# A change to a kernel

A Trainium2 kernel in raw Bass. Each change is traced through the code before it is run; then its result is given, and at the end why.

## The kernel

This version passes the check below. Parts that the changes do not touch are left out, as marked.

~~~python
from contextlib import ExitStack, contextmanager
import numpy as np
import concourse.bass as bass
import concourse.mybir as mybir
F32 = mybir.dt.float32
BF16 = mybir.dt.bfloat16
I32 = mybir.dt.int32
U16 = mybir.dt.uint16
ALU = mybir.AluOpType
ACT = mybir.ActivationFunctionType
AX = mybir.AxisListType.X
P = 128
# ... lines 13 to 18 left out
SLOTS = 8
# ... lines 20 to 24 left out
def cdiv(a, b):
    return -(-a // b)
class Chain:
    def __init__(self, eng, sem, base=0):
        self.eng, self.sem, self.base, self.n = eng, sem, base, 0
# ... lines 30 to 44 left out
def led(eng, n, body):
    body(0, True)
    if n > 1:
        with eng.Fori(1, n, 1) as i:
            body(i, False)
def gate(eng, g, sem, value):
    eng.wait_ge(sem, value)
    eng.sem_inc(g.passed[eng.engine], 1)
# ... lines 53 to 62 left out
    used = []
    def sem(name):
        used.append(g.nc.alloc_semaphore(name))
        return used[-1]
    with ExitStack() as scope, g.nc.Block() as block:
        g.shared, g.block, g.scope, outer, g.sem = True, block, scope, g.sem, sem
        yield
    g.shared, g.sem = False, outer
# ... lines 71 to 76 left out
    g.ones = g.sb("ones", [P, 256])
# ... lines 78 to 115 left out
    ctx = g.scope
    def sb(name, shape, dt=F32):
        return ctx.enter_context(nc.sbuf_tensor(f"{tag}_{name}", shape, dt))
# ... lines 119 to 128 left out
    tiles = (digits - 1) // per_tile if per_tile else 1
# ... lines 130 to 137 left out
    loaded = g.sem(f"{tag}_loaded")
# ... lines 139 to 147 left out
    padded = g.sem(f"{tag}_padded")
# ... lines 149 to 219 left out
        ch.step(dve.scalar_tensor_tensor(out=t0[:, :], in0=t1[:, :], scalar=float(out_chunks), in1=t0[:, :],
                                         op0=ALU.mult, op1=ALU.add))
# ... lines 222 to 252 left out
    ctx = g.scope
    at = ctx.enter_context(g.nc.sbuf_tensor(f"{tag}_at", [P, SLOTS], I32))
    what = ctx.enter_context(g.nc.sbuf_tensor(f"{tag}_what", [P, SLOTS], I32))
    staged = g.sem(f"{tag}_staged")
# ... lines 257 to 306 left out
    rows = edges // e.raw_chunks
    assert rows * e.raw_chunks == edges and rows <= P
    ctx = g.scope
    def sb(name):
        return ctx.enter_context(nc.sbuf_tensor(f"{e.tag}_{name}", [P, e.raw_chunks], I32))
    s, d, t = sb("src"), sb("dst"), sb("typ")
    blank = g.sem(f"{e.tag}_blank")
    loaded = g.sem(f"{e.tag}_in")
    chain = g.sem(f"{e.tag}_pack")
# ... lines 316 to 319 left out
        for to, of in ((s, src), (d, dst), (t, etype)):
# ... lines 321 to 339 left out
    ctx = g.scope
    def sb(name):
        return ctx.enter_context(nc.sbuf_tensor(f"{e.tag}_{name}", [P, e.raw_chunks], I32))
    s, d = sb("src"), sb("dst")
    blank = g.sem(f"{e.tag}_blank")
    loaded = g.sem(f"{e.tag}_in")
    looped = g.sem(f"{e.tag}_looped")
    chain = g.sem(f"{e.tag}_pack")
# ... lines 348 to 351 left out
        for to, k in ((s, 0), (d, 1)):
# ... lines 353 to 372 left out
    used = (edges + g.tiles * (P - 1)) // P
# ... lines 374 to 382 left out
    nodes, dim = ins["x"].shape
    g = Program()
    g.shared = False
    g.nc, g.nodes, g.dim, g.tiles = nc, nodes, dim, cdiv(nodes, P)
    with ExitStack() as ctx:
        g.sb = lambda name, shape, dt=F32: ctx.enter_context(nc.sbuf_tensor(name, shape, dt))
        g.sem = lambda name: ctx.enter_context(nc.semaphore(name))
# ... lines 390 to 392 left out
        hgt = make_graph(g, "hgt", ins["src"].shape[0], 400, True)
# ... lines 394 to 408 left out
    ctx = g.scope
    def sb(name):
        return ctx.enter_context(nc.sbuf_tensor(f"{e.tag}_{name}", [P, n], I32))
    w, before, after, dst, t0 = sb("w"), sb("before"), sb("after"), sb("dsts"), sb("dt0")
    far = ctx.enter_context(nc.sbuf_tensor(f"{e.tag}_far", [P, n], F32))
    blank = g.sem(f"{e.tag}_edge_blank")
    loaded = g.sem(f"{e.tag}_edge_loaded")
    chain = g.sem(f"{e.tag}_derive")
# ... lines 417 to 453 left out
    loaded = g.sem("x_loaded")
# ... lines 455 to 467 left out
    tiles = g.tiles
    ctx = g.scope
    def sb(name, shape):
        return ctx.enter_context(nc.sbuf_tensor(f"{tag}_{name}", shape, F32))
# ... lines 472 to 474 left out
    chain = g.sem(f"{tag}_chain")
    var_ready = g.sem(f"{tag}_var_ready")
    std_ready = g.sem(f"{tag}_std_ready")
    done = g.sem(f"{tag}_done")
# ... lines 479 to 490 left out
        ch.step(dve.scalar_tensor_tensor(out=diff[:, :, :], in0=diff[:, :, :], scalar=0.25,
                                         in1=diff[:, :, :], op0=ALU.mult, op1=ALU.mult))
        ch.step(dve.scalar_tensor_tensor(out=var[:, :, :], in0=var[:, :, :], scalar=1.0 / g.dim,
                                         in1=diff[:, :, :], op0=ALU.mult, op1=ALU.add))
# ... lines 495 to 511 left out
    ctx = g.scope
    kind = ctx.enter_context(nc.sbuf_tensor("kind", [P, g.tiles], I32))
    blank, loaded, made = g.sem("kind_blank"), g.sem("kind_loaded"), g.sem("kind_made")
    shape = [P, g.tiles, types]
# ... lines 516 to 535 left out
    types, dim, _ = ins["L0_gnn_Wk"].shape
    rels, heads, dk, _ = ins["L0_gnn_rel_att"].shape
    halves = dim // P
    hh = heads // halves
    wide = 3 * dim
    ctx = g.scope
    def sb(name, shape, dt=F32):
        return ctx.enter_context(nc.sbuf_tensor(f"hp_{name}", shape, dt))
    def psum(name, shape):
        return ctx.enter_context(nc.psum_tensor(f"hp_{name}", shape, F32))
    w = sb("w", [P, types, halves, wide])
    bias = sb("bias", [types, wide])
# ... lines 548 to 565 left out
    steps = 2 * halves * 2
# ... lines 567 to 686 left out
def gather_rows(pool, g, chunks, sources, staged, used, stage_base=0, used_base=0):
# ... lines 688 to 710 left out
    ctx = g.scope
# ... lines 712 to 715 left out
    hot_made, turned, copied, found = (g.sem(f"{tag}_{k}") for k in ("hot_made", "turned", "copied", "found"))
# ... lines 717 to 726 left out
    def copy(act, c, k, first):
        act.wait_ge(turned, c + 1)
        if not (first and k < deep):
            act.wait_ge(found, c + (1 - deep))
        act.copy(hot_t[:, k % deep, :], p_hot[:, k % 2, 0:P]).then_inc(copied, 1)
# ... lines 732 to 747 left out
    ctx = g.scope
# ... lines 749 to 751 left out
    staged, used, scored = g.sem("hs_staged"), g.sem("hs_used"), g.sem("hs_scored")
    got = [g.sem(f"hs_got{b}") for b in range(SLOTS)]
    make_hot, turn, copy, find, found, p_rows = dst_rows(g, "hq", e, q, g.dim)
    loops = e.chunks // SLOTS
# ... lines 756 to 798 left out
def segment_softmax(g, e, att, tiny):
# ... lines 800 to 802 left out
    groups = e.chunks // pieces
    length = groups * P
    tag = f"{e.tag}_sm"
    ctx = g.scope
    def sb(name, shape):
        return ctx.enter_context(nc.sbuf_tensor(f"{tag}_{name}", shape, F32))
    turned = sb("turned", [P, 3, groups, P])
# ... lines 810 to 815 left out
    rows = sb("rows", [1, 2 * P])
# ... lines 817 to 833 left out
    def _(dve):
# ... lines 835 to 847 left out
        def scan_pieces(data0, data1, op0, op1, least, neutral, back):
# ... lines 849 to 867 left out
            of = row_scan[:, :].rearrange("o (h c) -> o h c", h=heads)
# ... lines 869 to 912 left out
    def _(pe):
        def turn_body(i, first):
# ... lines 915 to 917 left out
            for n in range(3):
                mm = pe.transpose(p_turn[:, n, :], stage[:, n, :], g.ident[:, :])
            mm.then_inc(s["turn_done"], 1)
        led(pe, groups, turn_body)
        for r in range(1, rounds + 1):
            back = r % 2 == 0
# ... lines 924 to 938 left out
def hgt_sum(g, e, v_table, att, sums):
# ... lines 940 to 942 left out
    wide = g.dim + 1
    ctx = g.scope
    def sb(name, shape, dt=F32):
        return ctx.enter_context(nc.sbuf_tensor(f"ha_{name}", shape, dt))
# ... lines 947 to 952 left out
    staged, used, hot_made, counted = g.sem("ha_staged"), g.sem("ha_used"), g.sem("ha_hot"), g.sem("ha_counted")
    summed, added, begun = g.sem("ha_summed"), g.sem("ha_added"), g.sem("ha_begun")
# ... lines 955 to 962 left out
    def _(dve):
# ... lines 964 to 966 left out
        def add_batch(c, first):
            at = load_tiles(g, mybir.EngineType.DVE, e, c)
            for b in range(HALF):
# ... lines 970 to 972 left out
                to = sums[:, bass.ds(at[b], 1), :]
# ... lines 974 to 1009 left out
def hgt_update(g, ins, sums, y, type_hot, nodes_x):
    nc = g.nc
    types, dim, _ = ins["L0_gnn_Wa"].shape
    halves = dim // P
    ctx = g.scope
    def sb(name, shape, dt=F32):
        return ctx.enter_context(nc.sbuf_tensor(f"hu_{name}", shape, dt))
    w = sb("w", [P, types, halves, dim])
    bias = sb("bias", [types, dim])
# ... lines 1019 to 1033 left out
    shape = [P, g.tiles, types]
# ... lines 1035 to 1084 left out
    def _(pe):
        pe.wait_ge(s["loaded"], 16 * (types + 2))
        def body(t, first):
# ... lines 1088 to 1098 left out
            for k in range(types):
                for h in range(halves):
                    mm = pe.matmul(p_out[:, 0, 0:dim], xt[:, k * halves + h, :], w[:, k, h, :],
# ... lines 1102 to 1105 left out
def turn_nodes(g, tag, src, turned, weight, bias, product):
    nc = g.nc
    halves = g.dim // P
    n = weight.shape[1] if weight is not None else 0
    ctx = g.scope
    def sb(name, shape):
        return ctx.enter_context(nc.sbuf_tensor(f"{tag}_{name}", shape, F32))
    stage = sb("stage", [P, g.dim])
    now = sb("now", [P, halves, P])
# ... lines 1115 to 1117 left out
    if n:
        w = sb("w", [P, halves, n])
        b_row = sb("b_row", [1, n])
        p_prod = ctx.enter_context(nc.psum_tensor(f"{tag}_p_prod", [P, 1, 512], F32))
# ... lines 1122 to 1162 left out
    def _(pe):
        if n:
            pe.wait_ge(s["loaded"], 32)
        def body(t, first):
# ... lines 1167 to 1172 left out
            for h in range(halves):
                mm = pe.transpose(p_now[:, h, :], stage[:, h * P:(h + 1) * P], g.ident[:, :])
            mm.then_inc(s["turn_done"], 1)
            if n:
# ... lines 1177 to 1180 left out
                for h in range(halves):
                    mm = pe.matmul(p_prod[:, 0, 0:n], now[:, h, :], w[:, h, :], start=False,
# ... lines 1183 to 1186 left out
def top2_gates(g, tag, scores, gates):
    nc = g.nc
    n = scores.shape[2]
    shape = [P, g.tiles, n]
    ctx = g.scope
    def sb(name, width=n):
        return ctx.enter_context(nc.sbuf_tensor(f"{tag}_{name}", [P, g.tiles, width], F32))
    rest, is_top, pick = sb("rest"), sb("is_top"), [sb("pick0"), sb("pick1")]
    top, which = [sb("top0", 1), sb("top1", 1)], sb("which", 1)
    gap, ratio, first_w, second_w = sb("gap", 1), sb("ratio", 1), sb("first_w", 1), sb("second_w", 1)
    chain, gap_ready, ratio_ready = g.sem(f"{tag}_chain"), g.sem(f"{tag}_gap"), g.sem(f"{tag}_ratio")
    block = g.block
    @block.vector
    def _(dve):
        ch = Chain(dve, chain)
        count = g.count_f[:, 0:n].unsqueeze(1).to_broadcast(shape)
        of = scores
        for k in range(2):
# ... lines 1205 to 1212 left out
            if k == 0:
                ch.step(dve.scalar_tensor_tensor(out=rest[:, :, :], in0=pick[0][:, :, :], scalar=-BIG,
                                                 in1=scores[:, :, :], op0=ALU.mult, op1=ALU.add))
                of = rest
# ... lines 1217 to 1230 left out
def experts(g, tag, turned, gates, nodes_x, w1, b1, w2, b2, ln_g, ln_b):
    nc = g.nc
    count, dim, hidden = w1.shape
    halves, parts = dim // P, hidden // P
    span = 5
    groups = g.tiles // span
    wide = span * P
    cut = wide // 2
    assert groups * span == g.tiles and count % 2 == 0
    ctx = g.scope
    def sb(name, shape):
        return ctx.enter_context(nc.sbuf_tensor(f"{tag}_{name}", shape, F32))
    w1_sb, w2_sb = sb("w1", [P, 2, halves, hidden]), sb("w2", [P, 2, parts, dim])
    b1_sb, b2_sb = sb("b1", [P, 2, parts]), sb("b2", [1, 2, dim])
# ... lines 1245 to 1247 left out
    p_hid = ctx.enter_context(nc.psum_tensor(f"{tag}_p_hid", [P, 2, 2, 512], F32))
    p_out = ctx.enter_context(nc.psum_tensor(f"{tag}_p_out", [P, 2, 512], F32))
    names = ("norm_loaded", "xe_ready", "hid_done", "hid_ready", "out_done", "added")
    s = {k: g.sem(f"{tag}_{k}") for k in names}
    loaded = [g.sem(f"{tag}_loaded{k}") for k in range(2)]
# ... lines 1253 to 1262 left out
    def _(sp):
        if ln_g is not None:
            with nc.allow_non_contiguous_dma("a number per partition"):
# ... lines 1266 to 1268 left out
        def pair(i, first):
            for b in range(2):
                x = i * 2 + b
                if not first:
                    sp.wait_ge(s["added"], x * g.tiles - g.tiles)
# ... lines 1274 to 1278 left out
                with nc.allow_non_contiguous_dma("a number per partition"):
                    sp.dma_start(b1_sb[:, b, :], b1[one].rearrange("o (m p) -> p (o m)", p=P)).then_inc(
                        loaded[b], 16)
                sp.dma_start(b2_sb[:, b, :], b2[one]).then_inc(loaded[b], 16)
        led(sp, count // 2, pair)
    @block.vector
    def _(dve):
        if ln_g is not None:
            dve.wait_ge(s["norm_loaded"], 32)
        def body(n, gr, b, i, first):
            if ln_g is not None:
                if not first:
                    dve.wait_ge(s["hid_done"], n * parts)
                for h in range(halves):
                    at = bass.ds((i * 2 + b) * halves + h, 1)
                    dve.tensor_scalar(xe[:, h, :], turned[:, h, bass.ds(gr * wide, wide)], norm[:, 0, at],
                                      norm[:, 1, at], ALU.mult, ALU.add).then_inc(s["xe_ready"], 1)
            for j in range(span):
                t = gr * span + j
                dve.wait_ge(s["out_done"], n * span + (j + 1))
                if not (first and j == 0):
                    dve.wait_ge(s["added"], n * span + j)
                x_row = nodes_x[:, bass.ds(t, 1), :]
                dve.scalar_tensor_tensor(out=x_row, in0=p_out[:, j % 2:j % 2 + 1, 0:dim],
                                         scalar=gate_flat[:, bass.ds(t * count + (i * 2 + b), 1)],
                                         in1=x_row, op0=ALU.mult, op1=ALU.add).then_inc(s["added"], 1)
        each_group(dve, body)
        dve.wait_ge(s["added"], count * g.tiles)
    @block.scalar
    def _(act):
        def body(n, gr, b, i, first):
            for m in range(parts):
                act.wait_ge(s["hid_done"], n * parts + (m + 1))
                if m == 0 and not first:
                    act.wait_ge(s["out_done"], n * span)
                act.activation(hid[:, m, :].rearrange("p (k c) -> p k c", k=2), p_hid[:, m % 2, :, 0:cut],
                               ACT.Gelu, bias=b1_sb[:, b, m:m + 1]).then_inc(s["hid_ready"], 1)
        each_group(act, body)
    @block.tensor
    def _(pe):
        def body(n, gr, b, i, first):
# ... lines 1320 to 1322 left out
            for m in range(parts):
                if not (first and m < 2):
                    pe.wait_ge(s["hid_ready"], n * parts + (m - 1))
                for k in range(2):
                    for h in range(halves):
                        if ln_g is not None:
                            x = xe[:, h, k * cut:(k + 1) * cut]
                        else:
                            x = turned[:, h, bass.ds(gr * wide + k * cut, cut)]
                        mm = pe.matmul(p_hid[:, m % 2, k, 0:cut], w1_sb[:, b, h, m * P:(m + 1) * P], x,
                                       start=h == 0, stop=h == halves - 1)
                mm.then_inc(s["hid_done"], 1)
            for j in range(span):
                if j == 0:
                    pe.wait_ge(s["hid_ready"], n * parts + parts)
                if not (first and j < 2):
                    pe.wait_ge(s["added"], n * span + max(j - 1, 0))
                out = p_out[:, j % 2, 0:dim]
                pe.matmul(out, g.ones[0:1, 0:P], b2_sb[:, b, :], start=True, stop=False)
                for m in range(parts):
                    mm = pe.matmul(out, hid[:, m, j * P:(j + 1) * P], w2_sb[:, b, m, :], start=False,
                                   stop=m == parts - 1)
# ... lines 1345 to 1351 stand in the diff
    groups = tiles // span
# ... lines 1353 to 1411 stand in the diff
    @block.tensor
    def _(pe):
        pe.wait_ge(s["loaded"], 16 * 8)
        for r in range(blocks // per_round):
            for h in range(halves):
# ... lines 1417 to 1447 stand in the diff
                c = step * e.chunks + i * SLOTS + b
                if b % HALF == 0:
                    pe.wait_ge(s["hot_made"], step * (2 * loops) + i * 2 + (b // HALF + 1))
                pe.wait_ge(got[b], step * (loops * 16) + i * 16 + 16)
                if not (first and b < 2):
                    pe.wait_ge(s["added"], c - 1)
                for h in range(halves):
# ... lines 1455 to 1531 stand in the diff
            if not first:
                dve.wait_ge(s["added"], c)
            to = message[:, :, bass.ds(tile * P, P)]
            dve.tensor_tensor(to, to, p_msg[:, b, 0:halves * P].rearrange("p (h n) -> p h n", h=halves),
                              ALU.add).then_inc(s["added"], 1)
        def add_batch(i_c, first, step):
            at = load_tiles(g, mybir.EngineType.DVE, e, i_c)
            for b in range(HALF):
                add(i_c + b, at[b], b % 2, first and b == 0, step)
        def sum_edges(i, first, step):
            for h in range(2):
                i_c = i * SLOTS + h * HALF
                if not first:
                    dve.wait_ge(s["used"], step * e.chunks + (i_c - HALF))
# ... lines 1546 to 1581 stand in the diff
    halves = g.dim // P
    ctx = g.scope
    stage = ctx.enter_context(nc.sbuf_tensor(f"{tag}_stage", [P, halves, P], F32))
    p_back = ctx.enter_context(nc.psum_tensor(f"{tag}_p_back", [P, 1, 512], F32))
    staged, turn_done, added = g.sem(f"{tag}_staged"), g.sem(f"{tag}_turn_done"), g.sem(f"{tag}_added")
    block = g.block
    @block.vector
    def _(dve):
        def body(t, first):
            if not first:
                dve.wait_ge(turn_done, t)
            dve.tensor_scalar(stage[:, :, :], turned[:, :, bass.ds(t * P, P)], 1.0, None,
                              ALU.mult).then_inc(staged, 1)
            dve.wait_ge(turn_done, t + 1)
            row = nodes_x[:, bass.ds(t, 1), :]
            dve.tensor_tensor(row, row, p_back[:, :, 0:g.dim], ALU.add).then_inc(added, 1)
        led(dve, g.tiles, body)
        dve.wait_ge(added, g.tiles)
    @block.tensor
    def _(pe):
        def body(t, first):
            pe.wait_ge(staged, t + 1)
            if not first:
                pe.wait_ge(added, t)
            for h in range(halves):
                mm = pe.transpose(p_back[:, 0, h * P:(h + 1) * P], stage[:, h, :], g.ident[:, :])
            mm.then_inc(turn_done, 1)
        led(pe, g.tiles, body)
@phase
def gat_tables(g, ins, feats, src_table, to_row):
    nc = g.nc
    heads, per = ins["L1_ffn_att_src"].shape
    n = heads * per
    ctx = g.scope
    def sb(name, shape):
        return ctx.enter_context(nc.sbuf_tensor(f"gt_{name}", shape, F32))
# ... lines 1618 to 1620 left out
    loaded, chain, stored = g.sem("gt_loaded"), g.sem("gt_chain"), g.sem("gt_stored")
# ... lines 1622 to 1624 left out
    def _(sp):
        for k, v in enumerate((ins["L1_ffn_att_src"], ins["L1_ffn_att_dst"])):
            sp.dma_start(a[:, k, :], v.rearrange("(o h) x -> o (h x)", o=1).to_broadcast([P, n])).then_inc(
                loaded, 16)
        sp.wait_ge(ready, 1)
        sp.dma_start(src_table.rearrange("(t p) d -> p t d", p=P), from_row[:, :, :]).then_inc(stored, 16)
        sp.wait_ge(stored, 16)
    @block.vector
    def _(dve):
        ch = Chain(dve, chain)
        dve.wait_ge(loaded, 32)
        ch.step(dve.tensor_copy(from_row[:, :, 0:n], feats[:, :, :]))
        for k, to in enumerate((from_row[:, :, n:n + heads], to_row[:, :, :])):
            ch.step(dve.tensor_tensor(prod[:, :, :], feats[:, :, :],
                                      a[:, k, :].unsqueeze(1).to_broadcast([P, g.tiles, n]), ALU.mult))
            ch.step(dve.tensor_reduce(to, prod[:, :, :].rearrange("p t (h x) -> p t h x", h=heads), AX,
                                      ALU.add))
        dve.sem_inc(ready, 1)
@phase
def gat_scores(g, e, src_table, to_row, edge_feats, att):
# ... lines 1645 to 1647 left out
    ctx = g.scope
    def sb(name, shape, dt=F32):
        return ctx.enter_context(nc.sbuf_tensor(f"gs_{name}", shape, dt))
    from_rows = sb("from_rows", [P, SLOTS, n + heads])
    from_ids = sb("from_ids", [P, SLOTS], I32)
    both = sb("both", [P, SLOTS, heads])
    staged, used, kept, scored = g.sem("gs_staged"), g.sem("gs_used"), g.sem("gs_kept"), g.sem("gs_scored")
    got_from = [g.sem(f"gs_from{b}") for b in range(SLOTS)]
    make_hot, turn, copy, find, found, p_rows = dst_rows(g, "gd", e, to_row, heads)
    loops = e.chunks // SLOTS
    block = g.block
    @block.gpsimd
    def _(pool):
        led(pool, loops, gather_rows(pool, g, e.chunks, [(e.src_row, from_ids, src_table, from_rows, got_from)],
                                     staged, kept))
    @block.vector
    def _(dve):
        def body(i, first, last):
            for b in range(SLOTS):
# ... lines 1667 to 1672 left out
                dve.tensor_tensor(both[:, b, :], from_rows[:, b, n:n + heads], p_rows[:, b % 2, 0:heads],
                                  ALU.add).then_inc(used, 1)
                if b % HALF == HALF - 1:
                    slots = slice(b + 1 - HALF, b + 1)
                    at = bass.ds(i * SLOTS + (b + 1 - HALF), HALF)
# ... lines 1678 to 1702 left out
def gat_sum(g, e, edge_feats, att, sums):
# ... lines 1704 to 1706 left out
    ctx = g.scope
    hot = ctx.enter_context(nc.sbuf_tensor("gu_hot", [P, SLOTS, P], F32))
    p_sum = ctx.enter_context(nc.psum_tensor("gu_p_sum", [P, SLOTS, 512], F32))
    weighed, hot_made, summed, added = g.sem("gu_weighed"), g.sem("gu_hot_made"), g.sem("gu_summed"), g.sem("gu_added")
    block = g.block
    @block.vector
    def _(dve):
# ... lines 1714 to 1718 left out
        def add_batch(c, h, first):
            at = load_tiles(g, mybir.EngineType.DVE, e, c)
            for b in range(HALF):
# ... lines 1722 to 1724 left out
                to = sums[:, bass.ds(at[b], 1), :]
                bank = h * HALF + b
# ... lines 1727 to 1752 left out
def gat_router(g, ins, sums, scores):
    nc = g.nc
    heads, per = ins["L1_ffn_att_src"].shape
    n = heads * per
    shape = [P, g.tiles, n]
    ctx = g.scope
    def sb(name, s):
        return ctx.enter_context(nc.sbuf_tensor(f"gr_{name}", s, F32))
# ... lines 1761 to 1763 left out
    loaded, chain, var_ready, std_ready = (g.sem(f"gr_{k}") for k in ("loaded", "chain", "var", "std_ready"))
# ... lines 1765 to 1797 left out
def store_nodes(g, nodes_x, out):
    nc = g.nc
    whole = g.nodes // P
    stored = g.sem("out_stored")
    block = g.block
    @block.sync
    def _(sp):
        sp.dma_start(out[0:whole * P, :].rearrange("(t p) d -> p t d", p=P), nodes_x[:, 0:whole, :]).then_inc(
            stored, 16)
        sp.dma_start(out[whole * P:g.nodes, :], nodes_x[0:g.nodes - whole * P, whole, :]).then_inc(stored, 16)
        sp.wait_ge(stored, 32)
def build_rest(g, ins, out, hgt, gat):
    nc = g.nc
    padded = g.tiles * P
    halves = g.dim // P
    rels, heads = ins["L0_gnn_rel_pri"].shape
    types = ins["L0_gnn_skip"].shape[0]
    def table(name, shape):
        return nc.dram_tensor(name, shape, F32).ap()
    k_table, v_table = table("k_table", [rels * padded, g.dim]), table("v_table", [rels * padded, g.dim])
    h_table = table("h_table", [padded, g.dim])
    n_gat = ins["L1_ffn_W_gat"].shape[1]
    gat_heads = ins["L1_ffn_att_src"].shape[0]
    src_table = table("src_table", [padded, n_gat + gat_heads])
    node_shape = [P, g.tiles, g.dim]
    x = g.sb("nodes", node_shape)
    def scoped(own, name, shape):
        return own.enter_context(nc.sbuf_tensor(name, shape, F32))
    edge_memory(g, hgt)
    edge_memory(g, gat)
    with ExitStack() as own:
        for e in (hgt, gat):
            e.packed, e.words, e.place = (
                own.enter_context(nc.sbuf_tensor(f"{e.tag}_{name}", [P, e.raw_chunks], I32))
# ... lines 1832 to 1835 left out
        with together(g):
            load_nodes(g, ins["x"], x)
            load_types(g, ins["node_type_4"], type_hot)
            pack_typed(g, hgt, ins["src"], ins["dst"], ins["edge_type_8"])
            pack_looped(g, gat, ins["L1_ffn_edge_index"])
        rank_edges(g, hgt, 0)
        with together(g):
            scatter_edges(g, hgt, 0)
            rank_edges(g, gat, 0)
            layernorm(g, "ln0", x, y)
        with together(g):
            scatter_edges(g, gat, 0)
            rank_edges(g, hgt, 1)
        with together(g):
            scatter_edges(g, hgt, 1)
# ... lines 1851 to 1854 left out
        derive_edges(g, hgt)
        att = scoped(own, "att0", [P, hgt.chunks, heads])
        hgt_scores(g, hgt, q, k_table, att)
        segment_softmax(g, hgt, att, 0.0)
        sums = scoped(own, "sums0", [P, g.tiles, g.dim + 1])
        hgt_sum(g, hgt, v_table, att, sums)
        hgt_update(g, ins, sums, y, type_hot, x)
    with ExitStack() as own:
        count = ins["L0_ffn_Wr"].shape[1]
        gates = scoped(own, "gates0", [P, g.tiles, count])
        turned = scoped(own, "turned0", [P, halves, padded])
        with ExitStack() as inner:
            y = scoped(inner, "y1", node_shape)
            logits = scoped(inner, "logits0", [P, g.tiles, count])
            layernorm(g, "ln1", x, y)
            turn_nodes(g, "ro", y, None, ins["L0_ffn_Wr"], ins["L0_ffn_br"], logits)
            top2_gates(g, "g0", logits, gates)
            layernorm(g, "ln2", y, y)
            turn_nodes(g, "t0", y, turned, None, None, None)
        experts(g, "e0", turned, gates, x, ins["L0_ffn_W1"], ins["L0_ffn_b1"], ins["L0_ffn_W2"], ins["L0_ffn_b2"],
                ins["L0_ffn_ln_g"], ins["L0_ffn_ln_b"])
    with ExitStack() as own:
        state = scoped(own, "state", [P, halves, padded])
        with ExitStack() as inner:
# ... lines 1879 to 1885 stand in the diff
        turned = scoped(own, "turned1", [P, halves, padded])
        count = ins["L1_ffn_W1"].shape[0]
        gates = scoped(own, "gates1", [P, g.tiles, count])
        to_row = scoped(own, "to_row", [P, g.tiles, gat_heads])
        with ExitStack() as inner:
            y = scoped(inner, "y3", node_shape)
            feats = scoped(inner, "feats", [P, g.tiles, n_gat])
            layernorm(g, "ln4", x, y)
            turn_nodes(g, "t2", y, turned, ins["L1_ffn_W_gat"], None, feats)
            gat_tables(g, ins, feats, src_table, to_row)
        with ExitStack() as inner:
            att = scoped(inner, "att1", [P, gat.chunks, gat_heads])
            edge_feats = scoped(inner, "edge_feats", [P, gat.chunks, n_gat])
            sums = scoped(inner, "sums1", [P, g.tiles, n_gat])
            scores = scoped(inner, "scores", [P, g.tiles, count])
            gat_scores(g, gat, src_table, to_row, edge_feats, att)
            segment_softmax(g, gat, att, 1e-16)
            gat_sum(g, gat, edge_feats, att, sums)
            gat_router(g, ins, sums, scores)
            top2_gates(g, "g1", scores, gates)
        experts(g, "e1", turned, gates, x, ins["L1_ffn_W1"], ins["L1_ffn_b1"], ins["L1_ffn_W2"], ins["L1_ffn_b2"], None, None)
    store_nodes(g, x, out)
_INS = ['x', 'src', 'dst', 'edge_type_8', 'node_type_4', 'L0_gnn_Wk', 'L0_gnn_bk', 'L0_gnn_Wq', 'L0_gnn_bq',
        'L0_gnn_Wv', 'L0_gnn_bv', 'L0_gnn_Wa', 'L0_gnn_ba', 'L0_gnn_rel_att', 'L0_gnn_rel_msg', 'L0_gnn_rel_pri',
        'L0_gnn_skip', 'L0_ffn_Wr', 'L0_ffn_br', 'L0_ffn_ln_g', 'L0_ffn_ln_b', 'L0_ffn_W1', 'L0_ffn_b1',
        'L0_ffn_W2', 'L0_ffn_b2', 'L1_gnn_W1', 'L1_gnn_b1', 'L1_gnn_W2', 'L1_gnn_b2', 'L1_gnn_W_ih',
# ... lines 1912 to 1915 left out
def kernel(**inputs):
# ... lines 1917 to 1921 left out
    arrays, ins, outs = {}, {}, []
    for name in _INS:
        a = _np.ascontiguousarray(inputs[name])
        arrays[f"in_{name}_dram"] = a
        ins[name] = nc.dram_tensor(f"in_{name}_dram", a.shape, _mybir.dt.from_np(a.dtype), kind="ExternalInput").ap()
    for i, (shape, dtype) in enumerate(_OUTS):
        dt = _mybir.dt.from_np(_np.dtype(dtype))
        outs.append(nc.dram_tensor(f"out_{i}_dram", shape, dt, kind="ExternalOutput").ap())
    build(nc, ins, outs[0])
# ... lines 1931 to 1933 left out
~~~

## The check

Each version is built for the chip and then run in the instruction-level simulator with its race detector on. The run must end, and the outputs must be finite and agree with the reference within bounds. A version can fail by a data race, a semaphore race, a deadlock, NaN or inf, wrong values, a read of memory that it has not written, or a refusal by the build. The simulator fills memory that was never written with NaN and refuses most reads of bytes that still belong to an earlier tile.

## Change 1, to the kernel above

~~~diff
--- before.py
+++ after.py
@@ -1345,7 +1345,7 @@
                 mm.then_inc(s["out_done"], 1)
         each_group(pe, body)
 @phase
-def gated_graph(g, ins, e, state, steps, h_table):
+def gated_graph(g, ins, e, state, steps, h_table, nodes_x, x_saved):
     nc = g.nc
     dim, halves, tiles = g.dim, g.dim // P, g.tiles
     span = 5
@@ -1353,59 +1353,73 @@
     wide = span * P
     cut = wide // 2
     ends = 2 * groups
+    units = ends * halves
+    outs = 3 * halves
+    part = 400
+    parts = tiles * P // part
     loops = e.chunks // SLOTS
+    extra = loops - parts * outs
+    assert parts * part == tiles * P and extra >= 0
     mats = ((ins["L1_gnn_W1"], 1), (ins["L1_gnn_W2"], 1), (ins["L1_gnn_W_ih"], 3), (ins["L1_gnn_W_hh"], 3))
     blocks = sum(m for _, m in mats) * halves
     W1, W2, WI, WH = 0, dim, 2 * dim, 5 * dim
     ctx = g.scope
     def sb(name, shape, dt=F32):
         return ctx.enter_context(nc.sbuf_tensor(f"gg_{name}", shape, dt))
-    def psum(name, shape):
-        return ctx.enter_context(nc.psum_tensor(f"gg_{name}", shape, F32))
-    plain = sb("plain", [P, blocks, dim])
     w = sb("w", [P, halves, blocks * P])
     b1 = sb("b1", [P, halves])
-    b2 = sb("b2", [1, dim])
-    b_in, b_state = sb("b_in", [P, 3 * halves]), sb("b_state", [P, 3 * halves])
-    b_both = sb("b_both", [P, 3 * halves])
-    message = sb("message", [P, halves, tiles * P])
-    rows = sb("rows", [P, SLOTS, dim])
+    b2 = sb("b2", [P, dim])
+    b_in, b_state = sb("b_in", [P, outs]), sb("b_state", [P, outs])
+    b_both = sb("b_both", [P, outs])
+    from_state = sb("from_state", [P, outs, tiles * P])
     row_ids = sb("row_ids", [P, SLOTS], I32)
     hot = sb("hot", [P, SLOTS, P])
-    mid = sb("mid", [P, halves, wide])
-    h_out = sb("h_out", [P, span, dim])
-    gate_r, gate_z = sb("gate_r", [P, halves, cut]), sb("gate_z", [P, halves, cut])
-    fresh, move = sb("fresh", [P, halves, cut]), sb("move", [P, halves, cut])
-    p_big = psum("p_big", [P, 4, 512])
-    p_h = psum("p_h", [P, 2, 512])
-    p_msg = psum("p_msg", [P, 2, 512])
-    names = ("loaded", "turned", "turn_read", "summed_bias", "mid_done", "mid_ready", "h_done", "h_ready",
-             "h_stored", "staged", "used", "hot_made", "summed", "added", "cleared", "gru_done", "gates_made",
-             "reset_made", "fresh_made", "chain", "updated", "new_made")
+    mid = sb("mid", [P, 2, halves, wide])
+    shared = sb("shared", [P, 2 * span, dim])
+    rows = shared[:, 0:SLOTS, :]
+    gates = sb("gates", [P, 2, 2, cut])
+    fresh, move = sb("fresh", [P, 2, cut]), sb("move", [P, 2, cut])
+    p_all = ctx.enter_context(nc.psum_tensor("gg_p_all", [P, 6, 512], F32))
+    p_msg = ctx.enter_context(nc.psum_tensor("gg_p_msg", [P, 2, 512], F32))
+    in_x = nodes_x[:, :, :].rearrange("p t d -> p (t d)")
+    message = in_x.rearrange("p (h n) -> p h n", h=halves)
+    plain = nodes_x[:, 0:blocks, :]
+    names = ("saved", "loaded", "turned", "turn_read", "summed_bias", "mid_done", "mid_ready", "h_done", "h_ready",
+             "h_stored", "staged", "used", "hot_made", "added", "cleared", "state_done", "state_ready", "gru_done",
+             "gates_summed", "gates_made", "reset_made", "fresh_made", "chain", "updated", "restored")
     s = {k: g.sem(f"gg_{k}") for k in names}
     got = [g.sem(f"gg_got{b}") for b in range(SLOTS)]
     per_round = 4
     block = g.block
     @block.sync
     def _(sp):
+        sp.dma_start(x_saved.rearrange("(t p) d -> p t d", p=P), nodes_x[:, :, :]).then_inc(s["saved"], 16)
+        sp.wait_ge(s["saved"], 16)
         at = 0
-        for m, parts in mats:
-            sp.dma_start(plain[:, at:at + parts * halves, :], m.rearrange("(o p) i -> p o i", p=P)).then_inc(
+        for m, n in mats:
+            sp.dma_start(plain[:, at:at + n * halves, :], m.rearrange("(o p) i -> p o i", p=P)).then_inc(
                 s["loaded"], 16)
-            at += parts * halves
+            at += n * halves
         with nc.allow_non_contiguous_dma("a number per partition"):
             for to, of in ((b1, ins["L1_gnn_b1"]), (b_in, ins["L1_gnn_b_ih"]), (b_state, ins["L1_gnn_b_hh"])):
                 sp.dma_start(to[:, :], of.rearrange("(o p) -> p o", p=P)).then_inc(s["loaded"], 16)
-        sp.dma_start(b2[:, :], ins["L1_gnn_b2"].rearrange("(o n) -> o n", o=1)).then_inc(s["loaded"], 16)
+        sp.dma_start(b2[:, :], ins["L1_gnn_b2"].rearrange("(o n) -> o n", o=1).to_broadcast([P, dim])).then_inc(
+            s["loaded"], 16)
         with sp.Fori(0, steps, 1) as step:
-            with sp.Fori(0, groups, 1) as gr:
-                sp.wait_ge(s["h_ready"], step * tiles + gr * span + span)
-                sp.dma_start(h_table.rearrange("(n p) d -> p n d", p=P)[:, bass.ds(gr * span, span), :],
-                             h_out[:, :, :]).then_inc(s["h_stored"], 16)
+            for gr in range(groups):
+                sp.wait_ge(s["h_ready"], step * tiles + (gr + 1) * span)
+                sp.dma_start(h_table.rearrange("(n p) d -> p n d", p=P)[:, gr * span:(gr + 1) * span, :],
+                             shared[:, gr % 2 * span:(gr % 2 + 1) * span, :]).then_inc(s["h_stored"], 16)
         sp.wait_ge(s["h_stored"], steps * groups * 16)
+        sp.wait_ge(s["updated"], steps * units + units)
+        sp.dma_start(nodes_x[:, :, :], x_saved.rearrange("(t p) d -> p t d", p=P)).then_inc(s["restored"], 16)
+        sp.wait_ge(s["restored"], 16)
     @block.gpsimd
     def _(pool):
+        pool.wait_ge(s["turn_read"], blocks // per_round * halves)
         with pool.Fori(0, steps, 1) as step:
+            gate(pool, g, s["updated"], step * units + units)
+            pool.memset(in_x, 0.0).then_inc(s["cleared"], 1)
             gate(pool, g, s["h_stored"], step * (groups * 16) + groups * 16)
             led(pool, loops, gather_rows(pool, g, e.chunks, [(e.src_row, row_ids, h_table, rows, got)],
                                          s["staged"], s["used"], step * (2 * loops), step * e.chunks))
@@ -1417,31 +1431,30 @@
                 if r or h:
                     pe.wait_ge(s["turn_read"], r * halves + h)
                 for k in range(per_round):
-                    mm = pe.transpose(p_big[:, 0, k * P:(k + 1) * P],
+                    mm = pe.transpose(p_all[:, 0, k * P:(k + 1) * P],
                                       plain[:, r * per_round + k, h * P:(h + 1) * P], g.ident[:, :])
                 mm.then_inc(s["turned"], 1)
         pe.wait_ge(s["turn_read"], blocks // per_round * halves)
-        def mid_out(m):
-            return p_big[:, 2 * m:2 * m + 2, 0:cut]
-        def nodes_to_h(gr, first, step):
-            n = step * groups + gr
+        def to_mid(gr, step):
+            pe.wait_ge(s["updated"], step * units + (2 * gr + 2) * halves)
             for m in range(halves):
-                if not first:
-                    pe.wait_ge(s["mid_ready"], (n - 1) * halves + (m + 1))
+                if gr:
+                    pe.wait_ge(s["mid_ready"], step * (groups * halves) + ((gr - 1) * halves + m + 1))
                 for k in range(2):
+                    at = gr * wide + k * cut
                     for h in range(halves):
-                        mm = pe.matmul(p_big[:, 2 * m + k, 0:cut], w[:, h, W1 + m * P:W1 + (m + 1) * P],
-                                       state[:, h, bass.ds(gr * wide + k * cut, cut)], start=h == 0,
-                                       stop=h == halves - 1)
+                        mm = pe.matmul(p_all[:, 2 * m + k, 0:cut], w[:, h, W1 + m * P:W1 + (m + 1) * P],
+                                       state[:, h, at:at + cut], start=h == 0, stop=h == halves - 1)
                 mm.then_inc(s["mid_done"], 1)
-            pe.wait_ge(s["mid_ready"], n * halves + halves)
+        def to_h(gr, step):
+            pe.wait_ge(s["mid_ready"], step * (groups * halves) + (gr + 1) * halves)
             for j in range(span):
-                if not (first and j < 2):
-                    pe.wait_ge(s["h_ready"], n * span + max(j - 1, 0))
-                pe.matmul(p_h[:, j % 2, 0:dim], g.ones[0:1, 0:P], b2[:, :], start=True, stop=False)
+                n = gr * span + j
+                if n >= 2:
+                    pe.wait_ge(s["h_ready"], step * tiles + (n - 1))
                 for h in range(halves):
-                    mm = pe.matmul(p_h[:, j % 2, 0:dim], mid[:, h, j * P:(j + 1) * P],
-                                   w[:, h, W2:W2 + dim], start=False, stop=h == halves - 1)
+                    mm = pe.matmul(p_all[:, 4 + n % 2, 0:dim], mid[:, gr % 2, h, j * P:(j + 1) * P],
+                                   w[:, h, W2:W2 + dim], start=h == 0, stop=h == halves - 1)
                 mm.then_inc(s["h_done"], 1)
         def sum_edges(i, first, step):
             for b in range(SLOTS):
@@ -1455,77 +1468,89 @@
                     mm = pe.matmul(p_msg[:, b % 2, h * P:(h + 1) * P], rows[:, b, h * P:(h + 1) * P],
                                    hot[:, b, :], start=True, stop=True)
                 mm.then_inc(s["used"], 1)
+        def of_state(n, m, first, step):
+            if not first:
+                pe.wait_ge(s["state_ready"], step * (parts * outs) + n * outs + (m + 1 - outs))
+            for h in range(halves):
+                mm = pe.matmul(p_all[:, m, 0:part], w[:, h, WH + m * P:WH + (m + 1) * P],
+                               state[:, h, bass.ds(n * part, part)], start=h == 0, stop=h == halves - 1)
+            mm.then_inc(s["state_done"], 1)
         def gru(n, first, step):
-            q = step * ends + n
-            now = bass.ds(n * cut, cut)
             for k in range(halves):
-                if not (first and k == 0):
-                    pe.wait_ge(s["gates_made"], (q * halves + k) * 2)
-                    pe.wait_ge(s["reset_made"], (q * halves + k) * 2)
-                for bank, col, both in ((0, 0, True), (1, dim, True)):
+                if not first:
+                    pe.wait_ge(s["reset_made"], step * (2 * units) + n * (2 * halves) + (2 * k - 1))
+                for i in range(3):
+                    col = WI + i * dim + k * P
                     for h in range(halves):
-                        pe.matmul(p_big[:, bank, 0:cut], w[:, h, WI + col + k * P:WI + col + (k + 1) * P],
-                                  message[:, h, now], start=h == 0, stop=False)
-                    for h in range(halves):
-                        pe.matmul(p_big[:, bank, 0:cut], w[:, h, WH + col + k * P:WH + col + (k + 1) * P],
-                                  state[:, h, now], start=False, stop=h == halves - 1)
-                col = 2 * dim + k * P
-                for bank, of, first_col in ((2, message, WI), (3, state, WH)):
-                    for h in range(halves):
-                        mm = pe.matmul(p_big[:, bank, 0:cut], w[:, h, first_col + col:first_col + col + P],
-                                       of[:, h, now], start=h == 0, stop=h == halves - 1)
+                        mm = pe.matmul(p_all[:, 3 * k + i, 0:cut], w[:, h, col:col + P],
+                                       message[:, h, bass.ds(n * cut, cut)], start=h == 0, stop=h == halves - 1)
                 mm.then_inc(s["gru_done"], 1)
         with pe.Fori(0, steps, 1) as step:
-            pe.wait_ge(s["updated"], step * (ends * halves) + 1)
-            led(pe, groups, lambda gr, first: nodes_to_h(gr, first, step))
-            led(pe, loops, lambda i, first: sum_edges(i, first, step))
+            pe.wait_ge(s["reset_made"], step * (2 * units) + 1)
+            to_mid(0, step)
+            for gr in range(groups):
+                if gr + 1 < groups:
+                    to_mid(gr + 1, step)
+                to_h(gr, step)
+            pe.wait_ge(s["h_ready"], step * tiles + tiles)
+            def beside(n, first):
+                for m in range(outs):
+                    of_state(n, m, first, step)
+                    sum_edges(n * outs + m, first and m == 0, step)
+            led(pe, parts, beside)
+            if extra:
+                with pe.Fori(0, extra, 1) as i:
+                    sum_edges(i + parts * outs, False, step)
             pe.wait_ge(s["added"], step * e.chunks + e.chunks)
+            pe.wait_ge(s["state_ready"], step * (parts * outs) + parts * outs)
             led(pe, ends, lambda n, first: gru(n, first, step))
     @block.scalar
     def _(act):
         for r in range(blocks // per_round):
             for h in range(halves):
                 act.wait_ge(s["turned"], r * halves + h + 1)
-                act.copy(w[:, h, r * per_round * P:(r + 1) * per_round * P], p_big[:, 0, :]).then_inc(
+                act.copy(w[:, h, r * per_round * P:(r + 1) * per_round * P], p_all[:, 0, :]).then_inc(
                     s["turn_read"], 1)
-        act.wait_ge(s["summed_bias"], 1)
-        def nodes_to_h(gr, first, step):
-            n = step * groups + gr
-            for m in range(halves):
-                act.wait_ge(s["mid_done"], n * halves + (m + 1))
-                if not first and m == 0:
-                    act.wait_ge(s["h_done"], n * span)
-                act.activation(mid[:, m, :].rearrange("p (k c) -> p k c", k=2),
-                               p_big[:, 2 * m:2 * m + 2, 0:cut], ACT.Relu, bias=b1[:, m:m + 1]).then_inc(
-                    s["mid_ready"], 1)
+        act.wait_ge(s["summed_bias"], 2)
+        def keep_state(n, m, step):
+            act.wait_ge(s["state_done"], step * (parts * outs) + n * outs + (m + 1))
+            act.activation(from_state[:, m, bass.ds(n * part, part)], p_all[:, m, 0:part], ACT.Identity,
+                           bias=b_both[:, m:m + 1]).then_inc(s["state_ready"], 1)
+        def make_gates(n, k, step):
+            act.wait_ge(s["gates_summed"], step * units + n * halves + (k + 1))
+            act.activation(gates[:, k, :, :], gates[:, k, :, :], ACT.Sigmoid).then_inc(s["gates_made"], 1)
+        def make_fresh(n, k, back, step):
+            act.wait_ge(s["reset_made"], step * (2 * units) + n * (2 * halves) + (2 * k + 3 - 2 * back))
+            k = (k - back) % halves
+            act.activation(fresh[:, k, :], move[:, k, :], ACT.Tanh,
+                           bias=b_in[:, 2 * halves + k:2 * halves + k + 1]).then_inc(s["fresh_made"], 1)
         def gru(n, first, step):
-            q = step * ends + n
             for k in range(halves):
-                act.wait_ge(s["gru_done"], q * halves + (k + 1))
-                if not first and k == 0:
-                    act.wait_ge(s["updated"], step * (ends * halves) + (n * halves + 1))
-                act.activation(gate_r[:, k, :], p_big[:, 0, 0:cut], ACT.Sigmoid,
-                               bias=b_both[:, k:k + 1]).then_inc(s["gates_made"], 1)
-                act.activation(gate_z[:, k, :], p_big[:, 1, 0:cut], ACT.Sigmoid,
-                               bias=b_both[:, halves + k:halves + k + 1]).then_inc(s["gates_made"], 1)
-                act.wait_ge(s["reset_made"], (q * halves + k) * 2 + 2)
-                act.activation(fresh[:, k, :], move[:, k, :], ACT.Tanh,
-                               bias=b_in[:, 2 * halves + k:2 * halves + k + 1]).then_inc(s["fresh_made"], 1)
+                make_gates(n, k, step)
+                if not (first and k == 0):
+                    make_fresh(n, k, 1, step)
         with act.Fori(0, steps, 1) as step:
-            led(act, groups, lambda gr, first: nodes_to_h(gr, first, step))
+            for gr in range(groups):
+                for m in range(halves):
+                    act.wait_ge(s["mid_done"], step * (groups * halves) + (gr * halves + m + 1))
+                    if gr >= 2 and m == 0:
+                        act.wait_ge(s["h_done"], step * tiles + (gr - 1) * span)
+                    act.activation(mid[:, gr % 2, m, :].rearrange("p (k c) -> p k c", k=2),
+                                   p_all[:, 2 * m:2 * m + 2, 0:cut], ACT.Relu, bias=b1[:, m:m + 1]).then_inc(
+                        s["mid_ready"], 1)
+            with act.Fori(0, parts, 1) as n:
+                for m in range(outs):
+                    keep_state(n, m, step)
             led(act, ends, lambda n, first: gru(n, first, step))
+            make_fresh(ends - 1, halves - 1, 0, step)
     @block.vector
     def _(dve):
         dve.wait_ge(s["loaded"], 16 * 8)
-        dve.tensor_tensor(b_both[:, :], b_in[:, :], b_state[:, :], ALU.add).then_inc(s["summed_bias"], 1)
-        dve.sem_inc(s["updated"], 1)
-        def nodes_to_h(gr, first, step):
-            n = step * groups + gr
-            if not first:
-                dve.wait_ge(s["h_stored"], n * 16)
-            for j in range(span):
-                dve.wait_ge(s["h_done"], n * span + (j + 1))
-                dve.tensor_copy(h_out[:, j, :], p_h[:, j % 2, 0:dim]).then_inc(s["h_ready"], 1)
+        rz, n_part = slice(0, 2 * halves), slice(2 * halves, outs)
+        dve.tensor_tensor(b_both[:, rz], b_in[:, rz], b_state[:, rz], ALU.add).then_inc(s["summed_bias"], 1)
+        dve.tensor_scalar(b_both[:, n_part], b_state[:, n_part], 1.0, None, ALU.mult).then_inc(s["summed_bias"], 1)
+        dve.sem_inc(s["updated"], units)
+        dve.sem_inc(s["reset_made"], 1)
         def add(i_c, tile, b, first, step):
             c = step * e.chunks + i_c
             dve.wait_ge(s["used"], c + 1)
@@ -1546,36 +1571,55 @@
                 batch_hot(dve, g, e, i_c, hot[:, h * HALF:(h + 1) * HALF, :]).then_inc(s["hot_made"], 1)
                 if not (first and h == 0):
                     add_batch(i_c - HALF, first and h == 1, step)
+        def sum_gates(n, k, step):
+            dve.wait_ge(s["gru_done"], step * units + n * halves + (k + 1))
+            both = from_state[:, 0:2 * halves, :].rearrange("p (i k) n -> p k i n", k=halves)
+            dve.tensor_tensor(gates[:, k, :, :], p_all[:, 3 * k:3 * k + 2, 0:cut],
+                              both[:, k, :, bass.ds(n * cut, cut)], ALU.add).then_inc(s["gates_summed"], 1)
+        def reset(n, k, step):
+            dve.wait_ge(s["gates_made"], step * units + n * halves + (k + 1))
+            to = move[:, k:k + 1, :]
+            dve.tensor_tensor(to, gates[:, k:k + 1, 0, :],
+                              from_state[:, 2 * halves + k:2 * halves + k + 1, bass.ds(n * cut, cut)],
+                              ALU.mult).then_inc(s["reset_made"], 1)
+            dve.wait_ge(s["reset_made"], step * (2 * units) + n * (2 * halves) + (2 * k + 2))
+            dve.tensor_tensor(to, to, p_all[:, 3 * k + 2:3 * k + 3, 0:cut], ALU.add).then_inc(s["reset_made"], 1)
+        def update(n, k, step):
+            done = step * (2 * units) + n * (2 * halves) + 2 * k
+            old = state[:, k, bass.ds(n * cut, cut)]
+            dve.wait_ge(s["fresh_made"], step * units + n * halves + (k + 1))
+            dve.tensor_tensor(move[:, k, :], old, fresh[:, k, :], ALU.subtract).then_inc(s["chain"], 1)
+            dve.wait_ge(s["chain"], done + 1)
+            dve.tensor_tensor(move[:, k, :], move[:, k, :], gates[:, k, 1, :], ALU.mult).then_inc(s["chain"], 1)
+            dve.wait_ge(s["chain"], done + 2)
+            dve.tensor_tensor(old, fresh[:, k, :], move[:, k, :], ALU.add).then_inc(s["updated"], 1)
         def gru(n, first, step):
-            q = step * ends + n
-            now = bass.ds(n * cut, cut)
-            per = 4
             for k in range(halves):
-                dve.wait_ge(s["gates_made"], (q * halves + k) * 2 + 2)
-                dve.scalar_tensor_tensor(out=move[:, k, :], in0=p_big[:, 3, 0:cut],
-                                         scalar=b_state[:, 2 * halves + k:2 * halves + k + 1],
-                                         in1=gate_r[:, k, :], op0=ALU.add, op1=ALU.mult).then_inc(
-                    s["reset_made"], 1)
-                dve.wait_ge(s["reset_made"], (q * halves + k) * 2 + 1)
-                dve.tensor_tensor(move[:, k, :], move[:, k, :], p_big[:, 2, 0:cut], ALU.add).then_inc(
-                    s["reset_made"], 1)
-            dve.wait_ge(s["fresh_made"], q * halves + halves)
-            old = state[:, :, now]
-            dve.tensor_tensor(move[:, :, :], old, fresh[:, :, :], ALU.subtract).then_inc(s["chain"], 1)
-            dve.wait_ge(s["chain"], q * 2 + 1)
-            dve.tensor_tensor(move[:, :, :], move[:, :, :], gate_z[:, :, :], ALU.mult).then_inc(s["chain"], 1)
-            dve.wait_ge(s["chain"], q * 2 + 2)
-            dve.tensor_tensor(old, fresh[:, :, :], move[:, :, :], ALU.add).then_inc(s["updated"], halves)
+                if not first:
+                    update(n - 1, k, step)
+                sum_gates(n, k, step)
+                if k:
+                    reset(n, k - 1, step)
+                elif not first:
+                    reset(n - 1, halves - 1, step)
         with dve.Fori(0, steps, 1) as step:
-            led(dve, groups, lambda gr, first: nodes_to_h(gr, first, step))
-            dve.wait_ge(s["h_done"], step * tiles + tiles)
-            dve.memset(message[:, :, :], 0.0).then_inc(s["cleared"], 1)
+            for n in range(tiles):
+                gr = n // span
+                if n % span == 0 and gr >= 2:
+                    dve.wait_ge(s["h_stored"], step * (groups * 16) + (gr - 1) * 16)
+                dve.wait_ge(s["h_done"], step * tiles + (n + 1))
+                dve.tensor_tensor(shared[:, n % (2 * span), :], p_all[:, 4 + n % 2, 0:dim], b2[:, :],
+                                  ALU.add).then_inc(s["h_ready"], 1)
             dve.wait_ge(s["cleared"], step + 1)
             led(dve, loops, lambda i, first: sum_edges(i, first, step))
             add_batch(e.chunks - HALF, False, step)
             dve.wait_ge(s["added"], step * e.chunks + e.chunks)
+            dve.wait_ge(s["state_ready"], step * (parts * outs) + parts * outs)
             led(dve, ends, lambda n, first: gru(n, first, step))
-        dve.wait_ge(s["updated"], steps * ends * halves + 1)
+            reset(ends - 1, halves - 1, step)
+            for k in range(halves):
+                update(ends - 1, k, step)
+        dve.wait_ge(s["updated"], steps * units + units)
 @phase
 def add_turned(g, tag, turned, nodes_x):
     nc = g.nc
@@ -1879,7 +1923,7 @@
             y = scoped(inner, "y2", node_shape)
             layernorm(g, "ln3", x, y)
             turn_nodes(g, "t1", y, state, None, None, None)
-        gated_graph(g, ins, hgt, state, 6, h_table)
+        gated_graph(g, ins, hgt, state, 6, h_table, x, table("x_saved", [padded, g.dim]))
         add_turned(g, "at", state, x)
     derive_edges(g, gat)
     with ExitStack() as own:
~~~

### Trace

1. Diff hunks, in order.
   - Signature and sizes: `nodes_x`, `x_saved`, `units`, `outs`, `part`, `parts` and `extra` are added.
   - Buffers: `plain` and `message` become views of `nodes_x`. `rows` and the old `h_out` share `shared` (10 rows). `mid` is doubled, `from_state` is new, `b2` covers all partitions. PSUM becomes `gg_p_all` (6 banks) and `gg_p_msg` (2 banks).
   - sync: x is saved, weights go into `nodes_x`, h stores alternate halves of `shared`, x is restored.
   - gpsimd: clears the message and gates on `updated`.
   - tensor: `to_mid`/`to_h` are interleaved, `of_state` runs beside `sum_edges`, and `gru` uses only message products.
   - scalar: `keep_state`, `make_gates`, delayed `make_fresh`.
   - vector: bias add at h, then `sum_gates`, `reset`, `update`, pipelined.
   - caller: passes x and a DRAM table.

2. Sizes. The line that sets `tiles` or `dim` is not fully printed; the asserts need `tiles` to be a multiple of 25 and of 5. With 25 tiles and dim 256: `halves`=2, `groups`=5, `ends`=10, `cut`=320, `units`=20, `outs`=6, `parts`=8. With 416 chunks, `loops`=52 and `extra`=4. `plain` takes 16 of 25 rows. PSUM is 6+2=8 banks, exactly the number available, and each matmul output is at most 512 fp32.

3. Aliasing of `nodes_x`. Could the load of weights overtake the save? `sp.wait_ge(s["saved"], 16)` stops it. Could the memset hit `plain` before the transposes finish? Pool waits for `turn_read` at 8. Each copy there follows `turned`, so all reads are over. For later steps, `updated` at 20·step+20 follows all message matmuls, through `gru_done`, sums and resets. The restore waits for `updated` at steps·20+20. This aliasing is ordered.

4. `to_mid` and `updated`. DVE puts in 20 at the start; step s−1 adds 20 more, two per n. For gr=0, PE needs 20s+4, which is n=0 and 1 complete, columns 0 to 639. For gr=4 it needs 20s+20. Banks 0..3 are reused after `mid_ready` of gr−1, and at a step's start after `reset_made` at 40s+1, which is every reset of the previous step. The counts agree.

5. `to_h`, banks 4 and 5. For n=2, the wait is `h_ready` at 25s+1, so tile 0 has been read. For n=24 it is 25s+23, so tile 22 has been read. `mid[gr % 2]` is rewritten at gr=2 after `h_done` 25s+5, the end of gr=0. PE order is mid 0, mid 1, h 0, mid 2, h 1. ACT at gr=2 wants h 0, which is already issued before mid 2, so no cycle forms.

6. `shared` and the h stores. DVE fills rows 0..4 for gr=0, rows 5..9 for gr=1, and rows 0..4 again for gr=2. Sync issues store 0 after `h_ready` reaches 25s+5 and store 1 after 25s+10:
   `sp.wait_ge(s["h_ready"], step * tiles + (gr + 1) * span)`.
   No wait on `h_stored` stands between the two stores, and both end in `.then_inc(s["h_stored"], 16)`. At n=10 DVE runs
   `dve.wait_ge(s["h_stored"], step * (groups * 16) + (gr - 1) * 16)`,
   that is, 16 in step 0. Can that 16 be made of anything but store 0? By then `h_ready` is allowed to be 10, since DVE itself finished tiles 5..9 without waiting for a store. So store 1 can be in flight with store 0.

7. What 16 means there. The Trainium skill on DMA says the engines of one transfer finish independently, each posting its own +1, and that two DMAs in flight on one semaphore can let a wait for the first pass early. Eight increments from store 0 and eight from store 1 reach 16 while store 0 is still reading rows 0..4. Sharing the sync queue gives no completion order between them.
   Does another line close it? The removed code waited for `h_stored` at `n * 16` before every group, with one `h_out`, so only one store was outstanding. The new wait starts at gr=2. At gr=3 it wants 32 while stores 1 and 2 may be in flight; at gr=4, 48 with stores 2 and 3. Nothing closes it. DVE's `tensor_tensor` into `shared[:, 0, :]` can then overwrite bytes that store 0 still has to read.

8. The pool's gate on `h_stored` at 80s+80 needs all five stores complete, so the gathers into `rows` and from `h_table` are safe. The sync queue's final wait is a full total as well.

9. `of_state` beside `sum_edges`. Trip n=0: banks 0..5 are free, because `h_ready` at 25s+25 covers 4 and 5, and `mid_ready` at 10s+10, already waited in `to_h`, covers 0..3. Trip n=1, m=0: `state_ready` at 48s+1. Trip n=7, m=5: 48s+42, which is the read of n=6, m=5. Edge loops 0..47 run there and 48..51 in `extra`. `first and m == 0` skips the `added` wait only for the first two chunks.

10. `gru` counts. `reset_made` carries a base of 1. At n=1: k=0 needs 40s+3, the reset of (0,0); k=1 needs 40s+5, the reset of (0,1). At n=9, k=0 needs 40s+35, the reset of (8,0).
    ACT's `make_fresh(1,1,1)` waits for 40s+7, the reset of (1,0). The last `make_fresh` waits for 40s+41. DVE order is update (n−1,0), sum (n,0), reset (n−1,1), update (n−1,1), sum (n,1), reset (n,0); each awaits ACT or PE work that has no later DVE need. No cycle appears. `chain` at 40s+4n+2k+1 and +2 matches two per update.

11. The removed ACT wait on `updated`. `fresh[:, k]` is rewritten only after reset (n,k), which DVE issues after update (n−1,k). VectorE's queue is strict FIFO, and a `gates_made` wait lies between. This is weaker than the step 6 finding.

12. Arithmetic. Column m = i·2+k of `from_state` matches the `(i k)` view; r and z carry both biases, and the n part carries only `b_state`, with `b_in` added in Tanh. `h` gets `b2` once, on DVE. Values hold on an ordered run. No operand on gpsimd is in PSUM.

13. Weighing. Dataflow, bank reuse and counts elsewhere close. The one open place is `h_stored`: two stores outstanding on one semaphore and an intermediate threshold that increments of either can meet. It is reached in step 0 at gr=2. The overwrite of `shared` would follow from it, but the ambiguous wait is met first. A semaphore race is the forecast; a pass remains possible if the detector counts a queue's DMAs as completing in order.

Verdict before the run: it fails with a semaphore race (chance of passing: 23 in 100).

### Result

The version failed with a semaphore race.

~~~text
SemaphoreRace: SP (I-7277) increments semaphore 113:gg_h_stored from 16 to 32 and is not ordered after DVE (I-8901)'s wait for it >= 16, which can be met by SP (I-7273) (incremented it to 16) and also by this update: on hardware the wait may pass after either.
~~~

## Trying a fix

Steps 6 and 7 found this: SP I-7273 is store 0 (to 16), SP I-7277 store 1 (16 to 32), and DVE I-8901 waits for 16 at `gr` 2. A repair must order each store's increments after the preceding store's; an SP wait supplies that for every threshold.

~~~diff
--- before.py
+++ after.py
@@ -1409,4 +1409,6 @@
             for gr in range(groups):
                 sp.wait_ge(s["h_ready"], step * tiles + (gr + 1) * span)
+                if gr:
+                    sp.wait_ge(s["h_stored"], step * (groups * 16) + gr * 16)
                 sp.dma_start(h_table.rearrange("(n p) d -> p n d", p=P)[:, gr * span:(gr + 1) * span, :],
                              shared[:, gr % 2 * span:(gr % 2 + 1) * span, :]).then_inc(s["h_stored"], 16)
~~~

SP now issues store `gr` only after `16 * gr` of the step has arrived, so DVE's thresholds 16, 32 and 48 can only mean completed stores. Across steps, Pool's full gate orders the first store. Both halves of `shared` stay in use. SP waits only for stores already issued, so no cycle arises. The risk left is a hidden fault in the later `gru` pipeline, whose printed counts close. Chance of passing: 86 in 100.

The patched version passed the check.

The pass confirms that the added SP wait removes the reported race and that no further fault stops the check; the patched version was not run on a chip. The patch cures the fault with more order than needed: SP issues each store after a step's first only once the one before has landed, which gives up two stores in flight. A semaphore for each half of `shared`, with DVE and Pool waiting on the one that belongs to the store they need, would keep that, so the try's "must" is too strong: stores that are counted on different semaphores need no order between their increments. No other place shows the slip.

## Why change 1 failed

The rule comes from the message and from the Trainium skill's DMA page: a wait must not be satisfiable by a second transfer still in flight on its semaphore. Before the change, DVE waited for `n * 16` before refilling the one `h_out`, and Pool's full gate covered the turn of a step.

A chip could be harmed: partial completions of both stores can sum to 16, letting DVE overwrite rows that group 0's store still reads. That corruption was not run.

The trace in hindsight. The forecast was right, and steps 6 and 7 decided it. One slip in step 7: the removed code waited "before every group". It stood under `if not first:`, so group 0 of each step skipped it; the remark that only one store was outstanding survives. Of the other counts, `h_stored` 80s+80, `state_ready` 48s+42 and `reset_made` 40s+41 recompute correctly. Step 2's sizes are inferred, since the shape of `x` and the line that sets `chunks` are not printed. Its remark that the line setting `tiles` or `dim` is not fully printed is a slip: `nodes, dim = ins["x"].shape` and `cdiv(nodes, P)` both stand in the kernel. Step 13's doubt, whether the detector treats a queue's transfers as completing in order, is settled: it does not here. The cleared steps on banks, aliasing and `reset_made` fit the pass of the patched version, which keeps those lines.

To carry over. When one DMA staging buffer becomes two halves, check whether two transfers can now be in flight on one semaphore, and whether any wait is for less than their full total; if so, give each half its own semaphore, or make the issuing engine wait for the earlier transfer before it issues the next, which gives up their overlap.
